# A change to a kernel

A Trainium2 kernel in Tile. Each change is traced through the code before it is run; then its result is given, and at the end why.

## The inputs

From the reference program:

~~~python
kernel_name = 'mk_adj_ffn_d1_adj_256_b60fc5'
~~~

The reference program's inputs, by name, type and shape:

~~~text
x: float32 [4096, 256]
adj: float32 [4096, 4096]
L0_gnn_neigh_W: float32 [256, 256]
L0_gnn_lin_W: float32 [256, 512]
L0_ffn_ln1_w: float32 [256]
L0_ffn_ln2_w: float32 [256]
L0_ffn_wq: float32 [256, 256]
L0_ffn_wk: float32 [128, 256]
L0_ffn_wv: float32 [128, 256]
L0_ffn_wo: float32 [256, 256]
L0_ffn_router_w: float32 [8, 256]
L0_ffn_w1: float32 [8, 682, 256]
L0_ffn_w2: float32 [8, 256, 682]
L0_ffn_w3: float32 [8, 682, 256]
~~~

## The kernel

This version passes the check below. Parts that the changes do not touch are left out, as marked.

~~~python
from contextlib import ExitStack
from itertools import cycle
import concourse.bass as bass
import concourse.tile as tile
from concourse import mybir
from concourse.masks import make_identity, make_causal_mask
from concourse._compat import with_exitstack
F32 = mybir.dt.float32
I32 = mybir.dt.int32
SP = mybir.EngineType.SP
AF = mybir.ActivationFunctionType
ALU = mybir.AluOpType
AX = mybir.AxisListType
PSUM = bass.MemoryType.PSUM
P = 128
N = 4096
C = 256
NB = 8
TB = 4
NH, NKV, HD = 4, 2, 64
HEAD_ORDER = (0, 2, 1, 3)
NE = 8
HID = 682
NF = 5
TAIL = HID - NF * P
T0 = 64
ORDER = (3, 0, 4, 1, 5, 2, 6, 7)
W13 = 2 * NF * P + P
EPS_LN = 1e-5
EPS_RMS = 1e-6
LIMIT = 60.0
GR = 256
SM = 128
NA = -((NE * (GR - 1) - 2 * (N - 512)) // GR)
NW = -((NE * (GR - 1) - 2 * N) // GR)
NG = NW + (2 * N - NW * GR + NE * (SM - 1)) // SM
ALONE = 9
LAST = 5
RARE = 4
NM = NG - RARE
TURNS = list(range(ALONE)) + [
    g for _, g in sorted(
        ((g - first + 0.5) / (end - first), g)
        for first, end in ((ALONE, NW - LAST), (NW, NM)) for g in range(first, end)
    )
] + list(range(NW - LAST, NW)) + list(range(NM, NG))
PADS = 512 + SM
REG = N + SM
ROW = C + 1 + NE
@with_exitstack
def fast_kernel(
    ctx: ExitStack,
    tc: tile.TileContext,
    x: bass.AP,
    adj: bass.AP,
    neigh_w: bass.AP,
    lin_t: bass.AP,
# ... lines 58 to 70 left out
):
    nc = tc.nc
    ctx.enter_context(tc.manual_schedule())
    const = ctx.enter_context(tc.tile_pool(name="const", bufs=1))
# ... lines 75 to 82 left out
    ones = const.tile([P, P], F32, name="ones")
    nc.gpsimd.memset(ones, 1.0)
# ... lines 85 to 87 left out
    lists = tc.dram_tile([NE * REG + SM, ROW], F32, name="lists")
    acc_dram = tc.dram_tile([N + SM, C], F32, name="acc_dram")
# ... lines 90 to 102 left out
    cos_l = const.tile([P, TB, HD // 2], F32, name="cos_l")
    sin_l = const.tile([P, TB, HD // 2], F32, name="sin_l")
# ... lines 105 to 112 left out
    qT = [
# ... lines 114 to 122 left out
    def stats(pool, b, tiles=range(TB)):
# ... lines 124 to 139 left out
    vv = [kvp.tile([P, TB, NKV * HD], F32, name=f"vv{b}") for b in range(NB)]
    def ratio(pool, b):
        r = pool.tile([P, TB, 1], F32, tag="ratio", name=f"ratio_{b}")
        nc.vector.reciprocal(r, both[b])
        nc.vector.tensor_mul(r, r, rstd[b])
        return r
    def rotated(pool, b, t, hT, pj, ro, r2, cs, sn, unscale):
# ... lines 147 to 154 left out
        qk = pj[:, 0:QK].rearrange("p (h s d) -> p h s d", s=2, d=HD // 2)
        nc.vector.tensor_mul(
            ro.rearrange("p h s d -> p (h s) d"), qk.rearrange("p h s d -> p (h s) d"),
            cs.to_broadcast([P, 12, HD // 2]),
        )
        for s in range(2):
            nc.vector.tensor_mul(
                r2[:, :, s, :], qk[:, :, 1 - s, :], sn.to_broadcast([P, 6, HD // 2])
# ... lines 163 to 173 left out
    def heads(pool, b, t, hT, ro, sq, tr):
# ... lines 175 to 184 left out
        nc.scalar.copy(qT[b][:, :, t * P : (t + 1) * P], trf[:, 0:2, :])
        nc.scalar.copy(kT[b][:, t * P : (t + 1) * P], trf[:, 2, :])
        nc.scalar.copy(vv[b][:, t, :], trf[:, 3, :])
    with (
        tc.tile_pool(name="gw", bufs=1) as gw,
        tc.tile_pool(name="adjs", bufs=3) as adjs,
        tc.tile_pool(name="gs", bufs=1) as gs,
        tc.tile_pool(name="gx", bufs=2) as gx,
        tc.tile_pool(name="g_tr", bufs=2, space=PSUM) as p_tr,
        tc.tile_pool(name="g_pj", bufs=2, space=PSUM) as p_pj,
        tc.tile_pool(name="g_acc0", bufs=2, space=PSUM) as p_acc0,
        tc.tile_pool(name="g_acc1", bufs=2, space=PSUM) as p_acc1,
    ):
# ... lines 198 to 207 left out
        wn_sb, l2_sb = qT[4][:, :, 0:C], qT[5][:, :, 0:C]
# ... lines 209 to 211 left out
        l1_sb = qT[6][:, :, 0:C]
# ... lines 213 to 219 left out
        def load_tables(b):
            for k, table, last_sb in (("cos", cos, cos_l), ("sin", sin, sin_l)):
                t = last_sb
                if b < NB - 1:
                    t = gx.tile([P, TB, HD // 2], F32, tag=k, name=f"{k}_{b}", bufs=1)
# ... lines 225 to 228 left out
        def load_rest():
# ... lines 230 to 235 left out
            for j in range(2):
                nc.sync.dma_start(wo_sb[j * HD : (j + 1) * HD], wo_h[j])
# ... lines 238 to 240 left out
        def scale_rest():
            for c in range(2):
                for at, end, ln in (
                    (0, QK, ln1_sb), (QK, QK + NE, ln2_sb), (QK + NE, 512 + NE, ln1_sb)
                ):
                    w = wqkv_sb[:, c, at:end]
                    nc.scalar.activation(w, w, AF.Copy, scale=ln[:, c : c + 1])
        def turn_wo():
            transposed_wo = qT[5][:, :, 0:C]
# ... lines 250 to 255 left out
            nc.scalar.copy(transposed_wo, tr.rearrange("p c j i -> p c (j i)"))
        def router_wo():
            transposed_wo = qT[5][:, :, 0:C]
# ... lines 259 to 265 left out
            nc.scalar.copy(
                router_sb[:, :, 0:NE], ps[:, 0 : 2 * NE].rearrange("p (j e) -> p j e", j=2)
            )
        def fold():
            for c in range(2):
# ... lines 271 to 276 left out
                nc.scalar.copy(m_sb[:, c, :], pm[:, :C])
# ... lines 278 to 286 left out
        AT = {number: divmod(n, 2) for n, (number, _, _) in enumerate(BY_BANK)}
        def transposed(src, dst):
            for h in range(2):
# ... lines 290 to 294 left out
                nc.scalar.copy(dst[:, :, cols], tr.rearrange("p c t i -> p c (t i)"))
# ... lines 296 to 307 left out
        def turned_x(b):
            turned[b] = qT[b % 4]
# ... lines 310 to 318 left out
        sums_at = [
            (
                *(qT[NB - 1][:, c].rearrange("p (k i) -> p k i", k=2) for c in range(2)),
# ... lines 322 to 330 left out
        def halve(n):
            if n == NB * NB:
                return
            a = blocks.pop(n)
# ... lines 335 to 351 left out
            if jb == NB - 1:
                ends = all_s[:, :, 0, :]
                nc.gpsimd.tensor_add(ends, ends, all_s[:, :, 1, :])
                nc.gpsimd.tensor_add(ends[:, 0], ends[:, 0], ends[:, 1])
        def features(b):
            fT = turned.pop(b)
            for t in range(TB if b + 1 < NB else 0):
                normed_x(b + 1, t)
            for h in range(2):
                pj = p_pj.tile([P, 2, C], F32, tag="pj", name=f"pf_{b}_{h}")
                for t in range(2):
                    for c in range(2):
                        at = (2 * h + t) * P
                        nc.tensor.matmul(
                            pj[:, t, :], fT[:, c, at : at + P], l1_sb[:, c, :],
# ... lines 367 to 370 left out
        def aggregate(b, steps):
            acc = [
                pool.tile([P, 2, 2 * P], F32, tag="acc", name=f"acc_{b}_{k}")
                for k, pool in enumerate((p_acc0, p_acc0, p_acc1, p_acc1))
            ]
            p = {number: acc[bank][:, at, :] for number, (bank, at) in AT.items()}
            u2 = u4 = neighbours[1][:, 0]
            u3 = neighbours[1][:, 1]
            for jb in range(NB):
                if b:
                    halve(b * NB + jb + 1)
                m = halves_of.pop(b * NB + jb)
                if jb == 0 and b:
                    load_tables(b - 1)
                for i, (number, left, right) in enumerate(
                    BY_BANK if jb in (0, NB - 1) else PRODUCTS
                ):
                    bank, at = AT[number]
                    for k in range(2):
                        nc.tensor.matmul(
                            acc[bank][:, at, :], g[jb][:, right, k, :], m[left][:, k, :],
                            start=(jb == 0 and k == 0 and at == 0),
                            stop=(jb == NB - 1 and k == 1),
                            skip_group_check=True,
                        )
                    if i == 3:
                        if jb == NB - 1:
                            nc.scalar.copy(u2, p[1])
# ... lines 399 to 403 left out
                for step in steps.get((jb, "end"), ()):
# ... lines 405 to 410 left out
        def finish(b):
            made = {}
            def sums():
                tr = p_tr.tile([P, 2, 2, P], F32, tag="tr", name=f"degT_{b}")
                for t in range(TB):
                    nc.tensor.matmul(
                        tr[32 * t : 32 * (t + 1), 0, 0, :], ones[:, 0:32],
                        all_s[:, t // 2, 0, t % 2 * P : (t % 2 + 1) * P],
                        start=True, stop=True, skip_group_check=True, tile_position=(0, 32 * t),
                    )
                made["degT"] = gx.tile([P, P], F32, tag="degT", name=f"degs_{b}", bufs=1)
                nc.scalar.copy(made["degT"], tr[:, 0, 0, :])
            def degrees():
# ... lines 424 to 429 left out
                nc.vector.reciprocal(deg, deg)
# ... lines 431 to 446 left out
            return sums, degrees, linear
        def qkv(b):
# ... lines 449 to 462 left out
            def turn():
                made["hT"] = qT[b]
# ... lines 465 to 467 left out
            def rotate(t):
                pj = p_pj.tile([P, 512], F32, tag="pj", name=f"pq_{b}_{t}")
                ro, r2 = (
                    gx.tile([P, 6, 2, HD // 2], F32, tag=tag, name=f"{tag}_{b}_{t}", bufs=n)
# ... lines 472 to 478 left out
            def turn_heads(t):
                tr = p_tr.tile([P, 2, 2, P], F32, tag="tr", name=f"trq_{b}_{t}")
                heads(gx, b, t, made["hT"], *made.pop(t), tr)
# ... lines 482 to 508 left out
        for jb in range(NB):
# ... lines 510 to 514 left out
            if jb + 3 < NB:
                steps[jb, "end"] = [lambda b=jb + 3: turned_x(b)]
# ... lines 517 to 521 left out
        for b in range(NB):
            sums, degrees, linear = finish(b)
            if b:
                steps = {0: behind, (0, "end"): at_end}
                *amid, behind = qkv(b - 1)
                for jb, fs in enumerate(amid):
                    steps[jb + 1] = fs
            steps[NB - 1, "end"] = [sums]
            aggregate(b, steps)
            at_end = [degrees, linear]
        for step in (*behind, *at_end):
            step()
        load_tables(NB - 1)
    with (
        tc.tile_pool(name="sp", bufs=1) as sp,
        tc.tile_pool(name="eg", bufs=1) as eg,
        tc.tile_pool(name="ex", bufs=2) as ex,
        tc.tile_pool(name="ax", bufs=2) as ax,
        tc.tile_pool(name="a_sc0", bufs=1, space=PSUM) as p_sc0,
        tc.tile_pool(name="a_sc1", bufs=1, space=PSUM) as p_sc1,
        tc.tile_pool(name="a_sc2", bufs=1, space=PSUM) as p_sc2,
# ... lines 543 to 553 stand in the diff
            w = 512 - off
            ps = next(p_sc).tile([P, 2, 512], F32, tag="sc", name=f"sc_{b}_{p}_{s}")
            for j in range(2):
                hd = slice(j * HD, (j + 1) * HD)
                nc.tensor.matmul(
                    ps[:, j, :w], kT[sb][hd, i * P : (i + 1) * P], qT[b][hd, p, off:],
                    start=True, stop=True,
                )
            at = next(places) * 1024
            pt = pt_all[:, at : at + 1024].rearrange("p (j i) -> p j i", j=2)
            nc.scalar.activation(pt[:, :, :w], ps[:, :, :w], AF.Exp, scale=HD ** -0.5)
            if sb == b:
                nc.gpsimd.affine_select(
                    out=pt[:, :, 0:P], in_=pt[:, :, 0:P], pattern=[[0, 2], [1, P]],
                    compare_op=ALU.is_ge, fill=0.0, base=0, channel_multiplier=-1,
                )
            probs[b, p, s] = pt
        def totals(b, p, s):
# ... lines 572 to 578 stand in the diff
            before = probs[b, p, 0] if s == 1 and b else sums[b, p]
            nc.vector.tensor_add(
                sums[b, p][:, :, off:], before[:, :, off:], pt[:, :, : 512 - off]
            )
        def values(b, p, s):
            sb, i = divmod(s, TB)
            off = i * P if sb == b else 0
            pt = probs.pop((b, p, s))
            if s == 0:
                accs[b, p] = p_y.tile([P, 512], F32, tag="y", name=f"ya_{b}_{p}")
            for j in range(2):
                hd = slice(j * HD, (j + 1) * HD)
                nc.tensor.matmul(
                    accs[b, p][hd, off:], vv[sb][:, i, hd], pt[:, j, : 512 - off],
                    start=(s == 0), stop=(s == TB * b + TB - 1),
                )
# ... lines 595 to 612 stand in the diff
                normed(row[:, t, 0:C], b, t, rstd[b][:, t])
            flats[b] = row
        def project(b, h):
            x2 = flats[b][:, 2 * h : 2 * h + 2, 0:C]
            ps = p_ms.tile([P, 2, C], F32, tag="ms", name=f"po_{b}_{h}")
            for t in range(2):
                for c in range(2):
                    nc.tensor.matmul(
                        ps[:, t, :], ys[b, c][:, (2 * h + t) * P : (2 * h + t + 1) * P],
                        wo_sb[:, c, :], start=(c == 0), stop=(c == 1),
                    )
            nc.vector.tensor_add(x2, x2, ps)
        def residual(b):
            nc.gpsimd.tensor_add(res[b], res[b], flats[b][:, :, 0:C])
            put = nc.sync.dma_start(acc_blocks[b], res[b])
            if b == ORDER[-1]:
                free(put, "first sums", "the tokens of the first groups are others")
                join(put, "last x")
        def squared(b, h):
            if h == 0:
                squares[b] = ax.tile([P, TB, 1], F32, tag="ss", name=f"ss_{b}")
            for t in range(2 * h, 2 * h + 2):
                nc.scalar.activation(
                    qT[b][:, 0, 0:C], flats[b][:, t, 0:C], AF.Square, accum_out=squares[b][:, t]
                )
            if h == 1:
                power(squares[b], squares[b], 1.0 / C, EPS_RMS)
        def small(tag, b, n=NE):
            return ax.tile([P, TB, n], F32, tag=tag, name=f"{tag}_{b}")
        def over(v):
            return v.to_broadcast([P, TB, NE])
        def logits(b):
            ps = p_ms.tile([P, P], F32, tag="ms", name=f"lgT_{b}")
            for c in range(2):
                for t in range(TB):
                    nc.tensor.matmul(
                        ps[32 * t : 32 * (t + 1), :], router_sb[:, c, :],
                        ys[b, c][:, t * P : (t + 1) * P],
                        start=(c == 0), stop=(c == 1), skip_group_check=True,
                        tile_position=(0, 32 * t),
                    )
            lgT = ax.tile([P, P], F32, tag="lgT", name=f"lgs_{b}", bufs=1)
            nc.scalar.copy(lgT, ps)
            picks[b] = lgT
        def weigh(b):
            ri, lgT = squares.pop(b), picks[b]
            lg = p_ms.tile([P, TB, 32], F32, tag="ms", name=f"lg_{b}")
# ... lines 660 to 666 left out
            picks[b] = ri, pr
        def choose(b):
            pr = picks[b][1]
# ... lines 670 to 672 left out
            nc.vector.reciprocal(tot, tot)
# ... lines 674 to 694 left out
            den = small("r_den", b, 1)
            nc.vector.scalar_tensor_tensor(den, m1, 1e-9, m2, op0=ALU.add, op1=ALU.add)
            nc.vector.reciprocal(den, den)
            took = small("r_took", b)
            nc.vector.tensor_add(took, oh1, oh2)
            chosen[b] = oh1, oh2, m1, m2, den, took
        def place(b):
            row = flats[b]
            oh1, oh2, m1, m2, den, took = chosen.pop(b)
            k = ORDER.index(b)
            pl = p_ms.tile([P, 2, TB, NE], F32, tag="ms", name=f"pl_{b}")
            for i, w in ((0, tri), (1, ones)):
# ... lines 707 to 710 left out
            counts = ax.tile([P, 2, TB, NE], F32, tag="r_counts", name=f"counts_{b}", bufs=1)
            nc.vector.tensor_copy(counts, pl)
            place = small("r_place", b)
            nc.vector.tensor_copy(place[:, 0, :], run[k])
            for t in range(TB):
                to = run[k + 1] if t == TB - 1 else place[:, t + 1, :]
                nc.vector.tensor_add(to, place[:, t, :], counts[:, 1, t, :])
            nc.vector.tensor_add(place, place, counts[:, 0])
            slots = ax.tile([P, 2, TB, 1], I32, tag="r_slots", name=f"slots_{b}")
            for i, oh in ((0, oh1), (1, oh2)):
                at = small("r_cand", b)
                nc.vector.tensor_mul(at, oh, place)
                sl = small(f"r_sl{i}", b, 1)
                nc.vector.tensor_reduce(sl, at, AX.X, ALU.add)
# ... lines 725 to 728 left out
            nc.vector.tensor_mul(row[:, :, C + 1 : ROW], oh1, over(den))
            chosen[b] = slots
        def scaled(b, t):
            row = flats[b]
            x2 = row[:, t, 0:C]
            nc.gpsimd.tensor_scalar(x2, x2, picks[b][0][:, t], None, op0=ALU.mult)
# ... lines 735 to 742 left out
        gap = ax.tile([P, 1], F32, name="gap", bufs=1)
        def scatter(b, t, k):
            nc.gpsimd.memset(gap, 0.0)
            put = nc.gpsimd.indirect_dma_start(
                out=lists[:, :],
                out_offset=bass.IndirectOffsetOnAxis(ap=chosen[b][:, k, t, :], axis=0),
                in_=flats[b][:, t, :], in_offset=None,
            )
            free(put, "rows", "no two rows have the same place")
            join(put, "rows")
            if b == ORDER[-1]:
                free(put, "first reads", "the rows of the first groups are others")
                join(put, "late writes")
        hTs = [eg.tile([P, NF + 1, GR], F32, name=f"hT{n}") for n in range(2)]
        for t in hTs:
            nc.gpsimd.memset(t[:, NF, :], 0.0)
        def after(b):
            return [
                [None, lambda: inputs(b)],
                [None],
                [lambda: project(b, 0)],
                [lambda: project(b, 1)],
                [lambda: logits(b), lambda: squared(b, 0)],
                [None, lambda: squared(b, 1), lambda: residual(b)],
                [lambda: weigh(b)],
                [None],
                [None, lambda: choose(b)],
                [None, lambda: scaled(b, 0)],
                [None, lambda: scaled(b, 1)],
                [lambda: place(b), lambda: scaled(b, 2)],
                [None, lambda: scaled(b, 3), lambda: scatter(b, 0, 0)],
                [None, lambda: scatter(b, 0, 1), lambda: scatter(b, 1, 0)],
                [None, lambda: scatter(b, 1, 1), lambda: scatter(b, 2, 0)],
                [None, lambda: scatter(b, 2, 1), lambda: scatter(b, 3, 0)],
                [None, lambda: scatter(b, 3, 1)],
            ]
        def last_qkv():
            b, made = NB - 1, {}
            def scales():
                stats(ax, b)
# ... lines 783 to 785 left out
            def norm():
                made["h0"] = ax.tile([P, TB, ROW], F32, tag="row", name="h0_l")
                for t in range(TB):
                    normed(made["h0"][:, t, 0:C], b, t, both[b][:, t])
                made["ratio"] = ratio(ax, b)
                made["hT"] = qT[b]
            def turned(h):
                tr = p_ms.tile([P, 2, 2, P], F32, tag="ms", name=f"tr_l{h}")
# ... lines 794 to 798 left out
                nc.scalar.copy(
# ... lines 800 to 802 left out
            def rotate(t):
                pj = p_ms.tile([P, 512], F32, tag="ms", name=f"pq_l{t}")
                room = hTs[t % 2]
                ro, r2 = (
                    room.rearrange("p k i -> p (k i)")[:, k : k + 384].rearrange(
                        "p (h s d) -> p h s d", s=2, d=HD // 2
# ... lines 809 to 811 left out
                made[t] = ro, rotated(
                    ax, b, t, made["hT"], pj, ro, r2,
                    cos_l[:, t, None, :], sin_l[:, t, None, :], made["ratio"],
                )
            def turn_heads(t):
                tr = p_ms.tile([P, 2, 2, P], F32, tag="ms", name=f"trq_l{t}")
                heads(ax, b, t, made["hT"], *made.pop(t), tr)
# ... lines 819 to 827 left out
        def guard():
            six = {}
            def first():
                tn = p_ms.tile([P, 2, 2, P], F32, tag="ms", name="tn")
                nc.tensor.transpose(tn[0:6, 0, 0, :], norms, ident)
                six["top"] = ax.tile([6, 1], F32, tag="top", name="top", bufs=1)
                nc.vector.tensor_reduce(six["top"], tn[0:6, 0, 0, :], AX.X, ALU.max)
            def second():
                tn = p_ms.tile([P, 2, 2, P], F32, tag="ms", name="tn2")
                nc.tensor.transpose(tn[0:1, 0, 0, 0:6], six["top"], ident[0:6, 0:6])
                top = ax.tile([1, 6], F32, tag="six", name="six", bufs=1)
                nc.vector.tensor_copy(top, tn[0:1, 0, 0, 0:6])
                qk2 = ax.tile([1, 2, 2], F32, tag="qk2", name="qk2", bufs=1)
                nc.vector.tensor_mul(
                    qk2, top[:, 0:4].rearrange("o (p j) -> o p j", j=2),
                    top[:, None, 4:6].to_broadcast([1, 2, 2]),
                )
                most = ax.tile([1, 1], F32, tag="most", name="most", bufs=1)
                nc.vector.tensor_reduce(most, qk2.rearrange("o p j -> o (p j)"), AX.X, ALU.max)
                nc.vector.tensor_scalar(most, most, 64.0 * LIMIT * LIMIT, None, op0=ALU.is_le)
                nc.vector.tensor_scalar(
# ... lines 849 to 855 stand in the diff
            pad[:, C : C + 1].bitcast(I32), pattern=[[0, 1]], base=N, channel_multiplier=1
        )
        nc.sync.dma_start(lists[NE * REG :, :], pad)
        def step_iota(name, n, first, step):
            t = eg.tile([P, n], F32, name=name)
            nc.gpsimd.iota(
                t, pattern=[[step, n]], base=first, channel_multiplier=0,
                allow_small_or_imprecise_dtypes=True,
            )
            return t
        limits = {size: step_iota(f"limits{size}", N // size, 0, size) for size in (GR, SM)}
        groups = step_iota("groups", NG - NW, 0, 1)
        starts = {size: step_iota(f"starts{size}", NG - NW, 0, size) for size in (GR, SM)}
        base = eg.tile([P, NE + 1], F32, name="base")
        nc.gpsimd.iota(
            base, pattern=[[REG, NE + 1]], base=0, channel_multiplier=0,
            allow_small_or_imprecise_dtypes=True,
# ... lines 873 to 876 left out
        def make_table(b, whole, g0, n):
            size = GR if whole else SM
# ... lines 879 to 885 left out
            nc.vector.tensor_tensor(
                more, left[:, :, None].to_broadcast([P, NE, most]),
                limits[size][:, None, :].to_broadcast([P, NE, most]), op=ALU.is_gt,
# ... lines 889 to 892 left out
            ends = eg.tile([P, NE], F32, tag="ends", name="ends" + k)
            nc.vector.tensor_tensor_scan(
                ends, ones[:, 0:NE], ngf, 0.0, op0=ALU.mult, op1=ALU.add
            )
            past = eg.tile([P, n, NE], F32, tag="past", name="past" + k)
            nc.vector.tensor_tensor(
                past, ends[:, None, :].to_broadcast([P, n, NE]),
                groups[:, 0:n, None].to_broadcast([P, n, NE]), op=ALU.is_le,
# ... lines 901 to 909 left out
            nc.vector.tensor_mul(skips, past, skip[:, None, :].to_broadcast([P, n, NE]))
# ... lines 911 to 927 left out
            if whole:
                nc.vector.tensor_scalar_min(ends, ends, float(n))
                nc.vector.tensor_sub(left[:, 1:NE], ends[:, 1:NE], ends[:, 0 : NE - 1])
                nc.vector.tensor_copy(left[:, 0:1], ends[:, 0:1])
# ... lines 932 to 934 left out
            else:
                rest = eg.tile([1, 1], F32, name="rest")
                nc.vector.tensor_scalar(
                    rest, ends[0:1, NE - 1 : NE], float(n - RARE), None, op0=ALU.is_gt
                )
                nc.vector.tensor_max(rest, rest, too_large)
                nc.vector.tensor_copy(left_over, rest)
# ... lines 942 to 948 left out
        def write_pads():
            for e in range(NE):
                at = entry(pads_at[0:1, e : e + 1], e * REG + N - 512)
                put = nc.sync.dma_start(
                    lists[bass.ds(at, PADS), :].rearrange("(k p) c -> p k c", p=P),
                    pad[:, None, :].to_broadcast([P, PADS // P, ROW]),
                )
                free(put, "first reads", "the rows of the first groups come before the list's end")
                join(put, "late writes")
                free(put, "pads", "each is past the end of another list")
# ... lines 959 to 966 left out
        for n in range(2):
            at = n * (2 * W13 + W2)
            at13 += (pt_all[:, at : at + 2 * W13],)
            at2 += (pt_all[:, at + 2 * W13 : at + 2 * W13 + W2],)
        w13s = [a.rearrange("p (c w) -> p c w", c=2) for a in at13]
        w2s = [a.rearrange("p (k c) -> p k c", k=NF + 1) for a in at2]
        rows, hidden_of, inputs_of, expert_of = {}, {}, {}, {}
        def halves(i):
            return HALF if i < NW else 1
        def load13(k):
            i = TURNS[k]
            expert_of[i] = entry(table[0:1, 1, i : i + 1], NE - 1)
            nc.sync.dma_start(
                w13s[k % 5], w13[bass.ds(expert_of[i], 1)].rearrange("o p c w -> p (o c) w")
            )
        def load2(k):
            i = TURNS[k]
            nc.sync.dma_start(
                w2s[k % 5],
                w2[bass.ds(expert_of.pop(i), 1)].rearrange("o p k c -> p (o k) c"),
            )
        def load_rows(k):
# ... lines 989 to 995 stand in the diff
            if i < NA:
                free(get, "late writes", "the rows of the first groups are whole by then")
                join(get, "first reads")
            rows[i] = r
        def prepare(k, pool=p_y, tag="y"):
            i = TURNS[k]
            n = halves(i)
            tr = pool.tile([P, 2, n, P], F32, tag=tag, name=f"tx_{i}")
            for h in range(n):
                for c in range(2):
                    nc.tensor.transpose(
                        tr[:, c, h, :], rows[i][:, h, c * P : (c + 1) * P], ident
                    )
            xT = ex.tile([P, 2, n * P], F32, tag="xT", name=f"xT_{i}")
            for c in range(2):
                nc.scalar.activation(
# ... lines 1012 to 1017 left out
        def split(k, hT):
# ... lines 1019 to 1027 left out
            for n, s in enumerate(("S1", "S2", "S4")):
                m[s] = kT[first + n][:, 0 : 3 * P].rearrange("p (j i) -> p j i", j=3)
            for n, s in enumerate(("T1", "T2", "T4")):
# ... lines 1031 to 1041 left out
        def seven_products(k):
            i = TURNS[k]
            m = parts_of.pop(k)
            HC = C // 2
            banks = [
                pool.tile([P, 4, HC], F32, tag=tag, name=f"ye_{i}_{tag}")
                for pool, tag in ((p_y, "y"), (p_ms, "ms"))
# ... lines 1049 to 1053 left out
            ):
                n = len(p)
                p[number] = banks[n // 4][:, n % 4, :]
                for j in range(3):
                    nc.tensor.matmul(
                        p[number], m[left][:, j, :], m[right][:, j, :],
                        start=(n % 4 == 0 and j == 0), stop=(j == 2), skip_group_check=True,
# ... lines 1061 to 1064 left out
            nc.scalar.copy(u2, p[1])
# ... lines 1066 to 1073 left out
        def hidden(k, step=None, behind=None):
            i = TURNS[k]
            n = halves(i) * P
            w13_sb, xT = w13s[k % 5], inputs_of.pop(i)
            hT = hTs[k % 2][:, :, 0:n]
            free_bank = k >= SEVEN[0]
            for q in range(0, NF + 1, 2):
                ps = next(p_sc).tile([P, 2, 2, GR], F32, tag="sc", name=f"h_{i}_{q}")
# ... lines 1082 to 1089 left out
                si = ax.tile([P, 2, n], F32, tag="rden", name=f"si_{i}_{q}")
# ... lines 1091 to 1102 left out
            if behind is not None and free_bank:
                prepare(behind, p_ms, "ms")
# ... lines 1105 to 1107 left out
        def combine(k):
# ... lines 1109 to 1111 left out
            hT = hidden_of.pop(i)
            r = rows.pop(i)
            pick = ex.tile([P, n, NE], F32, tag="pick", name=f"pick_{i}")
            nc.vector.tensor_mul(
                pick, r[:, 0:n, C + 1 : ROW], mine[:, i : i + 1, :].to_broadcast([P, n, NE])
            )
            gt = ex.tile([P, n, 1], F32, tag="gt", name=f"gt_{i}")
            nc.vector.tensor_reduce(gt, pick, AX.X, ALU.add)
            y = ax.tile([P, HALF, C], F32, tag="yT1", name=f"y_{i}")
# ... lines 1121 to 1124 left out
            else:
                ps = [
                    pool.tile([P, HALF, C], F32, tag=tag, name=f"ye_{i}_{tag}")
                    for pool, tag in ((p_ms, "ms"), (p_y, "y"))[0 if last else 1 :]
# ... lines 1129 to 1138 left out
            for h in range(n):
# ... lines 1140 to 1149 left out
                at = bass.IndirectOffsetOnAxis(ap=r[:, h, C : C + 1].bitcast(I32), axis=0)
                nc.gpsimd.memset(gap, 0.0)
                put = nc.gpsimd.indirect_dma_start(
                    out=(acc_dram if k < NM - LAST else out)[:, :],
                    out_offset=at,
# ... lines 1155 to 1160 left out
                if i < NA:
                    free(put, "last x", "the tokens of the first groups are others")
                    join(put, "first sums")
# ... lines 1164 to 1174 left out
            load_rows(3)
        runs = [(b, p, s) for b in ORDER for p in range(2) for s in range(0, TB * b + TB, TB)]
        later, taken = {}, set()
        def at(n, steps):
            for fs in steps:
                if fs[0] is None:
                    fs = fs[1:]
                else:
                    while n in taken:
                        n += 1
                    taken.add(n)
                later.setdefault(n, []).extend(fs)
                n += 1
            return n
        def place_for_steps(n):
            for f in later.pop(n, []):
# ... lines 1191 to 1205 stand in the diff
            scores(*runs[0][:2], i)
        for n, (b, p, s) in enumerate(runs):
            ahead = TB if s == TB * b else TB // 2
            for i in range(ahead):
                totals(b, p, s + i)
            if n + 1 < len(runs):
                for i in range(TB):
                    scores(*runs[n + 1][:2], runs[n + 1][2] + i)
            place_for_steps(2 * n)
            for i in range(ahead, TB):
                totals(b, p, s + i)
            for i in range(TB):
                values(b, p, s + i)
# ... lines 1219 to 1225 stand in the diff
        def step():
            for f in next(rest, []):
                f()
        load13(2)
        load2(2)
        load13(3)
        load2(3)
        load13(4)
        for k in range(NM):
            if k == NM - 1:
                between = iter([lambda: None, lambda: combine(k - 1)])
            hidden(
                k, step if k < NM - 1 else lambda: next(between)(),
                k + 1 if k + 1 < NM else None,
            )
            step()
# ... lines 1242 to 1266 left out
):
    nc = tc.nc
    const = ctx.enter_context(tc.tile_pool(name="y_const", bufs=1))
    sb = ctx.enter_context(tc.tile_pool(name="y_sb", bufs=2))
    p_h = ctx.enter_context(tc.tile_pool(name="y_h", bufs=4, space=PSUM))
    p_y = ctx.enter_context(tc.tile_pool(name="y_y", bufs=2, space=PSUM))
# ... lines 1273 to 1275 left out
    tiles = const.tile([P, N // P], F32, name="y_tiles")
# ... lines 1277 to 1281 left out
    ys, numbers = [], []
# ... lines 1283 to 1289 left out
    for i in range(RARE):
        at = entry(table[0:1, 0, i : i + 1], NE * REG)
        r = sb.tile([P, ROW], F32, tag="r", name=f"y_rows_{i}")
        nc.sync.dma_start(r, lists[bass.ds(at, P), :])
# ... lines 1294 to 1326 left out
        for q in range(NF + 1):
            rows = slice(0, P) if q < NF else slice(T0, T0 + TAIL)
            nc.tensor.matmul(
                ps, hT[rows, q, :], w2_sb[rows, q, :], start=(q == 0), stop=(q == NF)
            )
        pick = sb.tile([P, NE], F32, tag="pick", name=f"y_pick_{i}")
        nc.vector.tensor_mul(pick, r[:, C + 1 : ROW], mine[:, i, :])
# ... lines 1334 to 1337 left out
        ys.append(y)
# ... lines 1339 to 1343 left out
    for t in range(N // P):
        ps = p_y.tile([P, C], F32, tag="y", name=f"y_add_{t}")
        for i in range(RARE):
# ... lines 1347 to 1350 left out
            nc.tensor.matmul(ps, mask, ys[i], start=(i == 0), stop=(i == RARE - 1))
# ... lines 1352 to 1373 left out
):
    nc = tc.nc
    const = ctx.enter_context(tc.tile_pool(name="z_const", bufs=1))
# ... lines 1377 to 1392 left out
    qT = [const.tile([P, 2, 512], F32, name=f"z_qT{b}") for b in range(NB)]
# ... lines 1394 to 1397 left out
    def layernorm_stats(pool, b):
# ... lines 1399 to 1404 left out
        nc.vector.reciprocal(mv[b][:, :, 1:2], sd)
# ... lines 1406 to 1410 left out
    def rms_scale(pool, src, b):
# ... lines 1412 to 1418 left out
        nc.vector.reciprocal(ri, rr)
# ... lines 1420 to 1423 left out
    vv = [kvp.tile([P, TB, NKV * HD], F32, name=f"z_vv{b}") for b in range(NB)]
    with (
        tc.tile_pool(name="z_gw", bufs=1) as gw,
        tc.tile_pool(name="z_adjs", bufs=4) as adjs,
        tc.tile_pool(name="z_gx", bufs=2) as gx,
        tc.tile_pool(name="z_g_acc", bufs=4, space=PSUM) as p_acc,
        tc.tile_pool(name="z_g_tr", bufs=2, space=PSUM) as p_tr,
        tc.tile_pool(name="z_g_pj", bufs=2, space=PSUM) as p_pj,
    ):
# ... lines 1433 to 1446 left out
        cos_sb = gw.tile([P, NB * TB, HD // 2], F32, name="z_cos_sb")
        nc.scalar.dma_start(cos_sb, cos.rearrange("(t p) d -> p t d", p=P))
        sin_sb = gw.tile([P, NB * TB, HD // 2], F32, name="z_sin_sb")
# ... lines 1450 to 1463 left out
        def transposed(src, dst, scale):
            for h in range(2):
# ... lines 1466 to 1472 left out
                if scale is None:
                    nc.scalar.copy(dst[:, :, cols], tr.rearrange("p c t i -> p c (t i)"))
# ... lines 1475 to 1480 left out
        def features(b):
# ... lines 1482 to 1488 left out
            for t in range(TB):
# ... lines 1490 to 1495 left out
                nc.scalar.copy(g[b][:, t, 0:C], pj[:, 0:C])
                nc.vector.tensor_add(res[b][:, t, :], res[b][:, t, :], pj[:, C : 2 * C])
        def aggregate(b):
# ... lines 1499 to 1509 left out
            for t in range(TB):
                deg = gx.tile([P, 2], F32, tag="deg", name=f"z_deg_{b}_{t}", bufs=4)
                nc.vector.tensor_scalar_add(deg[:, 0:1], acc[t][:, C : C + 1], 1.0)
                nc.vector.reciprocal(deg[:, 1:2], deg[:, 0:1])
# ... lines 1514 to 1517 left out
        def qkv(b):
# ... lines 1519 to 1529 left out
            for t in range(TB):
# ... lines 1531 to 1536 left out
                nc.scalar.copy(vv[b][:, t, :], pj[:, 384:512])
                qk = pj[:, 0:384].rearrange("p (h s d) -> p h s d", s=2, d=HD // 2)
                cs = cos_sb[:, b * TB + t, None, :]
                sn = sin_sb[:, b * TB + t, None, :]
                ro = gx.tile([P, 6, 2, HD // 2], F32, tag="ro", name=f"z_ro_{b}_{t}")
                r2 = gx.tile([P, 6, 2, HD // 2], F32, tag="r2", name=f"z_r2_{b}_{t}")
                nc.vector.tensor_mul(
                    ro.rearrange("p h s d -> p (h s) d"),
                    qk.rearrange("p h s d -> p (h s) d"),
                    cs.to_broadcast([P, 12, HD // 2]),
                )
                for s in range(2):
                    nc.vector.tensor_mul(
                        r2[:, :, s, :], qk[:, :, 1 - s, :], sn.to_broadcast([P, 6, HD // 2])
# ... lines 1551 to 1558 left out
                nc.scalar.copy(qT[b][:, :, t * P : (t + 1) * P], trf[:, 0:2, :])
# ... lines 1560 to 1567 left out
    with (
        tc.tile_pool(name="z_sp", bufs=4) as sp,
        tc.tile_pool(name="z_ax", bufs=2) as ax,
        tc.tile_pool(name="z_a_sc", bufs=3, space=PSUM) as p_sc,
        tc.tile_pool(name="z_a_tr", bufs=2, space=PSUM) as p_tr,
        tc.tile_pool(name="z_a_av", bufs=2, space=PSUM) as p_av,
        tc.tile_pool(name="z_a_ms", bufs=1, space=PSUM) as p_ms,
    ):
        probs, dens, avs, ys, flats = {}, {}, {}, {}, {}
        n_copies = [0]
        def scores(t, p):
            b, tt = divmod(t, TB)
            if p == 0:
                dens[t] = ax.tile([P, NH], F32, tag="den", name=f"z_den_{t}", bufs=3)
            s_sb = [sp.tile([P, N], F32, tag="s", name=f"z_s_{t}_{p}_{j}") for j in range(2)]
            mx = [ax.tile([P, NB + 2], F32, tag=f"mx{j}", name=f"z_mx_{t}_{p}_{j}") for j in range(2)]
            n = 0
            for sb in range(b + 1):
                w = 512 if sb < b else (tt + 1) * P
                pss = []
                for j in range(2):
                    ps = p_sc.tile([P, 512], F32, tag="sc", name=f"z_sc_{t}_{p}_{j}_{sb}")
                    hd = slice(j * HD, (j + 1) * HD)
                    nc.tensor.matmul(
                        ps[:, :w], qT[b][hd, p, tt * P : (tt + 1) * P], kT[sb][hd, :w],
# ... lines 1593 to 1596 left out
                for j in range(2):
                    if whole:
                        nc.vector.tensor_scalar(
                            s_sb[j][:, sb * 512 : sb * 512 + whole], pss[j][:, :whole],
                            HD ** -0.5, None, op0=ALU.mult, op1=ALU.max,
                            accum_out=mx[j][:, n : n + 1],
                        )
                    if sb == b:
                        diag = s_sb[j][:, t * P : (t + 1) * P]
                        nc.vector.scalar_tensor_tensor(
                            diag, pss[j][:, whole:w], HD ** -0.5, mask,
# ... lines 1608 to 1612 left out
            for j in range(2):
                neg = ax.tile([P, 1], F32, tag=f"neg{j}", name=f"z_neg_{t}_{p}_{j}")
                nc.vector.tensor_reduce(neg, mx[j][:, : n + 1], AX.X, ALU.max, negate=True)
                h = p + 2 * j
                nc.scalar.activation(
                    s_sb[j][:, : (t + 1) * P], s_sb[j][:, : (t + 1) * P], AF.Exp,
                    bias=neg, accum_out=dens[t][:, h : h + 1],
                )
            probs[t, p] = s_sb
        def values(t, p):
            b, tt = divmod(t, TB)
            if p == 0:
                avs[t] = p_av.tile([P, NH, HD], F32, tag="av", name=f"z_av_{t}")
            s_sb = probs.pop((t, p))
            units = [(j, sb) for j in range(2) for sb in range(b + 1)]
            pts = {}
            def transposes(u):
                j, sb = u
                k = TB if sb < b else tt + 1
                tr = p_tr.tile([P, TB, P], F32, tag="tr", name=f"z_trp_{t}_{p}_{j}_{sb}")
                for i in range(k):
                    s = sb * TB + i
                    nc.tensor.transpose(tr[:, i, :], s_sb[j][:, s * P : (s + 1) * P], ident)
                pt = ax.tile([P, TB, P], F32, tag="pt", name=f"z_pt_{t}_{p}_{j}_{sb}", bufs=3)
                if n_copies[0] % 5 < 3:
                    nc.scalar.copy(pt[:, :k, :], tr[:, :k, :])
                else:
                    nc.vector.tensor_copy(pt[:, :k, :], tr[:, :k, :])
                n_copies[0] += 1
                pts[u] = pt
            def products(u):
                j, sb = u
                pt = pts.pop(u)
                for i in range(TB if sb < b else tt + 1):
                    s = sb * TB + i
                    nc.tensor.matmul(
                        avs[t][:, p + 2 * j, :], pt[:, i, :],
                        vv[sb][:, i, j * HD : (j + 1) * HD],
                        start=(s == 0), stop=(s == t),
                    )
            transposes(units[0])
            for n, u in enumerate(units):
                if n + 1 < len(units):
                    transposes(units[n + 1])
                products(u)
            if p == 1:
                if tt == 0:
                    ys[b] = ax.tile([P, TB, NH, HD], F32, tag="y", name=f"z_y_{b}", bufs=1)
                rden = ax.tile([P, NH, 1], F32, tag="rden", name=f"z_rden_{t}")
                nc.vector.reciprocal(rden, dens.pop(t)[:, :, None])
                nc.vector.tensor_mul(
                    ys[b][:, tt], avs.pop(t), rden.to_broadcast([P, NH, HD])
                )
        def project(b):
            y = ys.pop(b).rearrange("p t h d -> p t (h d)")
            x2 = ax.tile([P, TB, C], F32, tag="x2", name=f"z_x2_{b}", bufs=1)
            for t in range(TB):
                layernorm(x2[:, t, :], b, t)
            for h in range(2):
# ... lines 1672 to 1677 left out
                yT = ax.tile([P, 2, 2, P], F32, tag="pt", name=f"z_yT_{b}_{h}", bufs=3)
                nc.scalar.copy(yT, tr)
                ps = p_ms.tile([P, 2, C], F32, tag="ms", name=f"z_po_{b}_{h}")
# ... lines 1681 to 1690 left out
            ri = rms_scale(ax, x2, b)
# ... lines 1692 to 1695 left out
            flats[b] = x2
        def route(b):
            x2 = flats.pop(b)
            flatT = qT[b]
# ... lines 1700 to 1712 left out
            lg = p_ms.tile([P, TB, NE], F32, tag="ms", name=f"z_lg_{b}")
# ... lines 1714 to 1719 left out
            def small(tag, n=NE):
                return ax.tile([P, TB, n], F32, tag=tag, name=f"z_{tag}_{b}", bufs=1)
            def over(v):
                return v.to_broadcast([P, TB, NE])
# ... lines 1724 to 1730 left out
            nc.vector.reciprocal(tot, tot)
# ... lines 1732 to 1748 left out
            den = small("r_den", 1)
            nc.vector.scalar_tensor_tensor(den, m1, 1e-9, m2, op0=ALU.add, op1=ALU.add)
            nc.vector.reciprocal(den, den)
# ... lines 1752 to 1754 left out
            nc.vector.tensor_mul(gate[b], oh1, over(den))
# ... lines 1756 to 1758 left out
        for n, (t, p) in enumerate(units):
            if n + 1 < len(units):
                scores(*units[n + 1])
            values(t, p)
            for f, b in later.pop(n, []):
# ... lines 1764 to 1771 left out
    with (
        tc.tile_pool(name="z_ew", bufs=2) as ew,
        tc.tile_pool(name="z_ex", bufs=2) as ex,
        tc.tile_pool(name="z_e_h", bufs=6, space=PSUM) as p_h,
        tc.tile_pool(name="z_e_y", bufs=2, space=PSUM) as p_y,
    ):
# ... lines 1778 to 1784 left out
        def hidden(e, b):
            w13_sb = weights[e][0]
            hT = ex.tile([P, NF + 1, 512], F32, tag="hT", name=f"z_hT_{e}_{b}")
            def product(m):
                ps = p_h.tile([P, 512], F32, tag="h", name=f"z_h_{e}_{b}_{m}")
                for c in range(2):
                    nc.tensor.matmul(
                        ps, w13_sb[:, c, m * P : (m + 1) * P], qT[b][:, c, :],
# ... lines 1793 to 1795 left out
            for k in range(NF):
                h1 = product(2 * k)
                h3 = product(2 * k + 1)
                si = ex.tile([P, 512], F32, tag="si", name=f"z_si_{e}_{b}_{k}", bufs=3)
# ... lines 1800 to 1802 left out
            si = ex.tile([P, 512], F32, tag="si", name=f"z_si_{e}_{b}_t", bufs=3)
# ... lines 1804 to 1808 left out
        def combine(e, b, hT):
            w2_sb = weights[e][1]
            for h in range(2):
                ps = p_y.tile([P, 2, C], F32, tag="y", name=f"z_ye_{e}_{b}_{h}")
                for t in range(2):
                    cols = slice((2 * h + t) * P, (2 * h + t + 1) * P)
                    for k in range(NF + 1):
                        rows = slice(0, P) if k < NF else slice(T0, T0 + TAIL)
                        nc.tensor.matmul(
                            ps[:, t, :], hT[rows, k, cols], w2_sb[rows, k, :],
# ... lines 1819 to 1829 left out
        before = None
# ... lines 1831 to 1854 left out
def _rope_tables():
    import numpy as np
    inv_freq = 1.0 / 10000.0 ** (np.arange(0, HD, 2, dtype=np.float32) / HD)
    freqs = np.outer(np.arange(N, dtype=np.float32), inv_freq)
    return np.cos(freqs).astype(np.float32), np.sin(freqs).astype(np.float32)
def _layout(i):
# ... lines 1861 to 1863 left out
    wq = i["L0_ffn_wq"].reshape(NH, HD, C)[list(HEAD_ORDER)].reshape(NH * HD, C)
# ... lines 1865 to 1895 left out
def kernel(**inputs):
# ... lines 1897 to 1902 left out
    for name, a in _layout(inputs).items():
# ... lines 1904 to 1915 left out
~~~

## The check

Each version is built for the chip and then run in the instruction-level simulator with its race detector on. The run must end, and the outputs must be finite and agree with the reference within bounds. A version can fail by a data race, a semaphore race, a deadlock, NaN or inf, wrong values, a read of memory that it has not written, or a refusal by the build. The simulator fills memory that was never written with NaN and refuses most reads of bytes that still belong to an earlier tile. Tile gives a tile its slot at its first write; tiles of one tag take their slots in the order in which the code first writes them, while other ready work may be reordered; a deadlock over slots is found when the kernel is built. The race detector takes semaphore waits and drains, with what follows from them, as order. Queue order serves between TensorE's matmuls and transposes, except in the row-tile case below; on another engine it does not order a compute instruction's write after an earlier compute instruction's read, whatever the distance. It also counts as data races, when nothing orders them, two engines on one PSUM bank and 32-partition quadrant, reads included; two matmuls from different row tiles of one tiling mode into one bank and quadrant; and two Pool instructions in which different Q7 cores both read or both write the same 16 partitions, the cores being counted from each operand's start partition. A wait on an engine's compute instruction covers its earlier compute instructions. Most reads of SBUF or PSUM bytes last written under another tensor's name are refused, padding included.

## Change 1, to the kernel above

~~~diff
--- before.py
+++ after.py
@@ -543,11 +543,19 @@
         tc.tile_pool(name="a_y", bufs=1, space=PSUM) as p_y,
         tc.tile_pool(name="a_ms", bufs=1, space=PSUM) as p_ms,
     ):
+        HALF = GR // P
         pt_all = sp.tile([P, 9 * 1024], F32, name="pt_all")
         places = cycle(range(9))
         p_sc = cycle((p_sc0, p_sc2, p_sc1))
-        probs, sums, accs, ys, flats, chosen, squares, picks = ({} for _ in range(8))
+        probs, sums, accs, ys, flats, chosen, squares, picks, narrows = ({} for _ in range(9))
         puts = []
+        sum_all = ax.tile([P, 2 * 1024], F32, name="sum_all", bufs=1)
+        rows_all = ex.tile([P, 5 * HALF * ROW], F32, name="rows_all", bufs=1)
+        sum_rooms = [
+            room.rearrange("p (j i) -> p j i", j=2)
+            for room in (sum_all[:, 0:1024], rows_all[:, 0:1024], sum_all[:, 1024:2048])
+        ]
+        inverses = tc.dram_tile([2, NH, 512], F32, name="inverses")
         def scores(b, p, s):
             sb, i = divmod(s, TB)
             off = i * P if sb == b else 0
@@ -572,7 +580,7 @@
             off = max(s - TB * b, 0) * P
             pt = probs[b, p, s]
             if s == 0:
-                sums[b, p] = ax.tile([P, 2, 512], F32, tag="sum", name=f"sum_{b}_{p}")
+                sums[b, p] = sum_rooms[(2 * ORDER.index(b) + p) % 3]
                 if b == 0:
                     nc.vector.tensor_copy(sums[b, p], pt)
                 return
@@ -595,18 +603,45 @@
         def unload(b, p):
             ys[b, p] = ax.tile([P, 512], F32, tag=f"yT{p}", name=f"yT_{b}_{p}")
             nc.scalar.copy(ys[b, p], accs.pop((b, p)))
-        def normalize(b, p):
-            den = p_ms.tile([P, 512], F32, tag="ms", name=f"dn_{b}_{p}")
-            total = sums.pop((b, p))
-            for j in range(2):
-                nc.tensor.matmul(
-                    den[j * HD : (j + 1) * HD, :], ones[:, 0:HD], total[:, j, :],
-                    start=True, stop=True,
-                )
-            rden = ax.tile([P, 512], F32, tag="rden", name=f"rden_{b}_{p}")
-            nc.scalar.copy(rden, den)
-            nc.vector.reciprocal(rden, rden)
-            nc.vector.tensor_mul(ys[b, p], ys[b, p], rden)
+        def denominators(b):
+            den = p_ms.tile([P, 512], F32, tag="ms", name=f"dn_{b}")
+            for p in range(2):
+                total = sums.pop((b, p))
+                for j in range(2):
+                    h = 2 * p + j
+                    nc.tensor.matmul(
+                        den[32 * h : 32 * (h + 1), :], ones[:, 0:32], total[:, j, :],
+                        start=True, stop=True, skip_group_check=True, tile_position=(0, 32 * h),
+                    )
+            dens = ax.tile([P, 512], F32, tag="rden", name=f"dens_{b}")
+            nc.scalar.copy(dens, den)
+            narrow = ax.tile([P, 16], F32, tag="narrow", name=f"narrow_{b}")
+            for h in range(NH):
+                nc.sync.dma_start(
+                    narrow[32 * h : 32 * (h + 1), :],
+                    dens[32 * h : 32 * h + 1, :].rearrange("o (k i) -> o k i", i=16),
+                )
+            narrows[b] = narrow
+        def inverted(b):
+            narrow = narrows.pop(b)
+            nc.vector.reciprocal(narrow, narrow)
+            at = ORDER.index(b) % 2
+            nc.sync.dma_start(
+                inverses[at].rearrange("h (k i) -> (h k) i", i=16), narrow
+            )
+            narrows[b] = [
+                ax.tile([P, 512], F32, tag="rden", name=f"rden_{b}_{p}") for p in range(2)
+            ]
+            for p in range(2):
+                for j in range(2):
+                    h = 2 * p + j
+                    nc.sync.dma_start(
+                        narrows[b][p][j * HD : (j + 1) * HD, :],
+                        inverses[at, h : h + 1, :].to_broadcast([HD, 512]),
+                    )
+        def normalize(b):
+            for p, rden in enumerate(narrows.pop(b)):
+                nc.vector.tensor_mul(ys[b, p], ys[b, p], rden)
         def inputs(b):
             row = ax.tile([P, TB, ROW], F32, tag="row", name=f"row_{b}")
             for t in range(TB):
@@ -849,7 +884,6 @@
                     too_large, most, -2.0, 2.0, op0=ALU.mult, op1=ALU.add
                 )
             return [first], [None], [second]
-        HALF = GR // P
         pad = eg.tile([P, ROW], F32, name="pad")
         nc.gpsimd.memset(pad, 0.0)
         nc.gpsimd.iota(
@@ -989,7 +1023,8 @@
             i = TURNS[k]
             n = halves(i)
             at = entry(table[0:1, 0, i : i + 1], NE * REG - (GR if i < NW else 0))
-            r = ex.tile([P, HALF, ROW], F32, tag="rows", name=f"rows_{i}", bufs=5)
+            r = rows_all[:, k % 5 * HALF * ROW : (k % 5 + 1) * HALF * ROW]
+            r = r.rearrange("p (h c) -> p h c", h=HALF)
             get = nc.sync.dma_start(
                 r[:, 0:n, :], lists[bass.ds(at, n * P), :].rearrange("(h p) c -> p h c", p=P)
             )
@@ -1191,15 +1226,14 @@
                 f()
         ends = {}
         for n, (b, p, s) in enumerate(runs[:-1]):
-            if s == TB * b:
-                ends[b, p] = at(2 * n + 3, [[lambda b=b, p=p: normalize(b, p)]])
+            if s == TB * b and p:
+                ends[b] = at(2 * n + 3, [[lambda b=b: denominators(b)]])
+                at(ends[b] + 1, [[None, lambda b=b: inverted(b)]])
+                at(ends[b] + 3, [[None, lambda b=b: normalize(b)]])
         at(0, last_qkv())
         end = 0
         for b in ORDER[:-1]:
-            start = max(ends[b, 1] + 2, end - 4)
-            while any(start - 2 < place <= start + 4 for place in ends.values()):
-                start += 1
-            end = at(start, after(b))
+            end = at(max(ends[b] + 2, end - 4), after(b))
         at(end, [[None, begin_experts]])
         at(2 * len(runs) - 2, [[lambda: prepare(0, p_ms, "ms")]])
         for i in range(TB):
@@ -1219,7 +1253,11 @@
             if s == TB * b:
                 unload(b, p)
             place_for_steps(2 * n + 1)
-        rest = [[lambda: normalize(ORDER[-1], 1)]] + after(ORDER[-1]) + [
+        nothing = [lambda: None]
+        rest = [
+            [lambda: denominators(ORDER[-1])], nothing, [lambda: inverted(ORDER[-1])], nothing,
+            [lambda: inputs(ORDER[-1])], [lambda: normalize(ORDER[-1])],
+        ] + after(ORDER[-1])[1:] + [
             [lambda: make_table(NB, True, NA, NW - NA)], [lambda: make_table(NB, False, NW, NG - NW)],
         ]
         rest = iter([fs for fs in ([f for f in fs if f] for fs in rest) if fs])
~~~

### Trace

1. The diff, hunk by hunk.
 - Setup: `HALF` moves up. New tiles are `sum_all` [P,2048], `rows_all` [P,5*530=2650] and the DRAM tile `inverses` [2,4,512], plus three views, `sum_rooms`.
 - `totals`: sums become views, picked by `(2 * ORDER.index(b) + p) % 3`.
 - `normalize(b, p)` splits into `denominators(b)`, `inverted(b)` and `normalize(b)`. They use one "ms" bank, tag "rden" for `dens` and two `rden` tiles, a new tag "narrow", and DMAs on the sync queue.
 - `load_rows`: rows become views of `rows_all`.
 - Placement: one denominator step per block; the search loop for `start` goes.
 - `rest`: six steps for the last block stand before `after(ORDER[-1])[1:]`.

2. Are the sum rooms overwritten before they are read? The run numbers are b=3: 0–7, b=0: 8–9, b=4: 10–19, b=1: 20–23, b=5: 24–35, b=2: 36–41, b=6: 42–55, b=7: 56–71. `at(2 * n + 3, ...)` gives places 17, 21, 41, 49, 73, 85, 113, all free because these are reserved first. The tightest case is block 3, in rooms 0 and 1. Place 17 is the end of run 8, and (0,1) writes room 0 at the start of run 9, so the read is written first. Block 0 uses rooms 2 and 0, read at place 21 (end of run 10); (4,1) writes room 2 at run 15. For b=6, rooms 0 and 1 are read at 113 (end of run 56), and (7,1) writes room 0 at run 64. No room is lost.

3. Does `rows_all[:, 0:1024]` meet the row slots? Slots 0 and 1 cover columns 0–529 and 530–1059, so they do overlap. Room 1 is last used by index 6, p=1 (13 % 3 = 1); block 7 takes rooms 14 % 3 = 2 and 15 % 3 = 0, both in `sum_all`. `begin_experts` is placed after the steps of block 6, later than 113. Both uses are under the one name, in a tile whose accesses Tile orders. Reads take `r[:, 0:n, :]`, which the load has filled. This is sound.

4. Is each sum whole at its first read? For b=0 the `tensor_copy` of a full `pt` fills it; otherwise s=1 has off = 0 and writes all 512 columns of both halves. The reads come later.

5. The new matmuls: four go to `den[32 * h : 32 * (h + 1), :]` with `tile_position=(0, 32 * h)`. K is 128, so the row tile is one; the four column tiles lie in separate quadrants, 512 fp32 fill one bank, and each has `start=True`. The Trainium skill's PSUM page makes the zero region the bank times the written quadrants, so no matmul clears another's bits. All 128 partitions are written before the copy.

6. Are the numbers right? Row 32h of `dens` is cut to 32 x 16 in `narrow[32 * h : ...]`. `inverses[at]` seen as "(h k) i" restores [4,512]. Head h = 2p + j goes to the HD partitions of half j, where `values` puts that head. The source [1,32,16] and the destination [32,16] hold equal counts in the same order, and later source dims step within the partition. Nothing printed shows the builder refusing the differing rank. The DRAM write and reads concern a tracked tile; the reused half `at` recurs two blocks later.

7. Tag "rden" in attention has two slots and three tiles per block. At 17 `dens_3` takes slot 0; at 19 `rden_3_0` takes slot 1 and `rden_3_1` takes slot 0, after the DMAs that read `dens_3`. At 21 `normalize(3)` reads both; it was appended before `denominators(0)`, so `dens_0` comes after it. Block 0 follows at 21, 23 and 25; the remaining blocks lie further apart. `project(b, 0)` is at ends+4 or later, past the normalize at ends+3. These slots turn over in code order.

8. Who else takes "rden" in the experts phase? `si = ax.tile([P, 2, n], F32, tag="rden", name=f"si_{i}_{q}")`, in `hidden`, once for each q in `range(0, NF + 1, 2)`, that is three times a group. `rest` is run by `step`, passed to `hidden` and called at least once more after it. The list `between` for the last group has two entries, which suggests two calls within `hidden`; the calls themselves are in left-out lines. On that count group 0 runs `denominators(7)`, `nothing` and then `inverted(7)`; group 1 runs `nothing`, `inputs(7)` and then `normalize(7)`.

9. With that order, at the end of group 0 `inverted(7)` writes `rden_7_0` and `rden_7_1`, filling both slots. Group 1 then writes `si` for q=0. Its slot is that of `rden_7_0`, which is released only by `nc.vector.tensor_mul(ys[b, p], ys[b, p], rden)` in `normalize(7)`, traced after the whole of `hidden(1)`. If the calls fall elsewhere, three steps still lie between `inverted` and `normalize`, and a single `si` between them suffices.

10. Does that close into a cycle? The `si` write waits for a VectorE product of `normalize(7)`. The consumer of `si` lies in left-out lines; a gate product on VectorE would be ahead of `normalize(7)` in code order and would wait for `si`. The kernel enters `tc.manual_schedule()`; if it keeps each engine in the order of the code, VectorE stands on that product while the release is behind it. If ready work may move, `normalize(7)` needs only `ys` and the landed `rden`, and could pass ahead. The careful placing of every step points to code order.

11. Did the old code have this? Old `normalize` wrote and consumed its `rden` within one step, so no "rden" tile was held over a `hidden`. The change introduces the hold.

12. The remaining places. Space: `sum_all` equals the two old "sum" slots and `rows_all` the five old row slots; "narrow" is small. The search loop that went only moved starts; the "yT" slots still turn over, since `logits(0)` at about 37 precedes the unload of (1,0) at run 21. `reciprocal` on [P,16] in SBUF is legal on VectorE.

13. Weighing: sums, rows, matmuls and layout hold. The fault found is that both "rden" slots are held by `rden_7_0` and `rden_7_1` while `hidden` asks for `si` of the same tag before `normalize(7)`. It would be met at the build as a deadlock over slots; what could save the version is reordering on VectorE. The forecast is a deadlock, with real doubt over the scheduling mode.

Verdict before the run: it deadlocks (chance of passing: 42 in 100).

### Result

The version deadlocked.

~~~text
DeadlockException: Deadlock detected!
Tile si_1_0_6918 (needed by I-6919, InstActivation from kernel.py::1126) is waiting for a slot of tag 'rden' of pool 'ax' (bufs=2); all of that tag's slots are held by rden_7_0_6894, rden_7_1_6895.
Tile ye_0_y_6969 (needed by I-6970, InstMatmult from kernel.py::1168) is waiting for a slot of tag 'y' of pool 'a_y' (bufs=1); all of that tag's slots are held by tx_2_6921.
If the tiles on a line above must be live at the same time, raise bufs= for their tag or give some of them another tag.
  line 1950, in kernel: with _tile.TileContext(nc) as tc:
~~~

## Trying a fix

Step 9 found it: `rden_7_0` and `rden_7_1` hold both slots of tag 'rden' in pool 'ax', so `si_1_0` waits. The second line follows: `tx_2` keeps the bank `ye_0_y` needs, likely behind that activation. The last block needs other room; `sum_all` is dead after `denominators(7)`.

~~~diff
--- before.py
+++ after.py
@@ -631,5 +631,7 @@
             )
             narrows[b] = [
-                ax.tile([P, 512], F32, tag="rden", name=f"rden_{b}_{p}") for p in range(2)
+                sum_all[:, p * 512 : (p + 1) * 512] if b == ORDER[-1]
+                else ax.tile([P, 512], F32, tag="rden", name=f"rden_{b}_{p}")
+                for p in range(2)
             ]
             for p in range(2):
@@ -1254,9 +1256,9 @@
                 unload(b, p)
             place_for_steps(2 * n + 1)
-        nothing = [lambda: None]
         rest = [
-            [lambda: denominators(ORDER[-1])], nothing, [lambda: inverted(ORDER[-1])], nothing,
-            [lambda: inputs(ORDER[-1])], [lambda: normalize(ORDER[-1])],
-        ] + after(ORDER[-1])[1:] + [
+            [lambda: denominators(ORDER[-1])],
+            [lambda: inverted(ORDER[-1]), lambda: inputs(ORDER[-1])],
+            [lambda: normalize(ORDER[-1]), lambda: project(ORDER[-1], 0)],
+        ] + after(ORDER[-1])[3:] + [
             [lambda: make_table(NB, True, NA, NW - NA)], [lambda: make_table(NB, False, NW, NG - NW)],
         ]
~~~

Block 7's inverses take columns of `sum_all` whose sums were already read, so nothing holds 'rden' across `hidden` and no space is added. The steps before the tables return from 20 to the original 16, because a later `make_table` could miss a table read in left-out lines. Wider risks are faults hidden by the deadlock, such as the DMA shapes or the tracking of `inverses`. These leave moderate doubt. Chance of passing: 77 in 100.

The patched version passed the check.

The run confirms that the patched version builds and passes the check; it was not run on a chip. Block 7's inverses in `sum_all` hold no 'rden' slot, so the patch cures the fault for the check. It gives up the two `nothing` steps, and two pairs of calls share a step. That regrouping guessed at table reads in left-out lines, and no run tested it alone. On step 8's count it also puts `normalize(7)` before group 1, so the run does not show whether the regrouping or the new room was enough by itself to free `si_1_0`.

## Why change 1 failed

The deciding rule comes from the message: a tag has only `bufs` slots, here two, and a waiting tile needs one freed. The release stood later in the code than the waiting write, and VectorE was likely kept from it by an earlier product that reads `si`; those lines are left out. In the old kernel, `normalize` created and consumed its one `rden` within a single call.

On a chip. The build stops while the instructions are being ordered, so no program exists and nothing reaches a chip.

The trace in hindsight. The forecast was right. Step 9 decided it, on the tile tag shared with step 8's `si`. One statement there is false: "three steps still lie between `inverted` and `normalize`"; there are two, `nothing` and `inputs(7)`. The argument survives. Step 8's two calls within `hidden` and step 10's VectorE consumer rested on left-out lines, and step 12's place for `logits(0)` on the unseen length of `last_qkv`. The result settles step 10's doubt: reordering did not bring `normalize(7)` forward. The trace did not foresee the second wait, `ye_0_y` behind `tx_2`. The patched version keeps what steps 2 to 5 examined, and adds a later use of `sum_all`; it passed in the simulator.

To carry over. When a change splits a step so that tiles are written in one scheduled step and released in a later one, list every other user of their tag that the code writes in between, and count the slots against the tiles held.
